# A change to a kernel

A Trainium2 kernel in raw Bass. Each change is traced through the code before it is run; then its result is given, and at the end why.

## The inputs

From the reference program:

~~~python
kernel_name = 'mk_decoder_preln_d2_seqx_r4_2d8516'
~~~

The reference program's inputs, by name, type and shape:

~~~text
x: float32 [32, 128, 256]
ctx_1024: float32 [32, 128, 256]
itok_BxS_8_8191: int32 [32, 128]
itok_BxS2_1_8191: int32 [32, 128]
mask_BxSxS2_if1: int32 [32, 128, 128]
L0_attn_Wq: float32 [256, 256]
L0_attn_bq: float32 [256]
L0_attn_Wl: float32 [256, 64]
L0_attn_bl: float32 [64]
L0_attn_Wk: float32 [64, 256]
L0_attn_bk: float32 [256]
L0_attn_Wv: float32 [64, 256]
L0_attn_bv: float32 [256]
L0_attn_Wo: float32 [256, 256]
L0_attn_bo: float32 [256]
L0_xattn_W_q: float32 [256, 256]
L0_xattn_W_k: float32 [256, 256]
L0_xattn_W_v: float32 [256, 256]
L0_xattn_W_o: float32 [256, 256]
L0_ffn_Wr: float32 [256, 8]
L0_ffn_br: float32 [8]
L0_ffn_W1: float32 [8, 256, 1024]
L0_ffn_b1: float32 [8, 1024]
L0_ffn_W2: float32 [8, 1024, 256]
L0_ffn_b2: float32 [8, 256]
L1_attn_norm1_w: float32 [256]
L1_attn_norm2_w: float32 [256]
L1_attn_in_proj_w: float32 [1280, 256]
L1_attn_out_proj_w: float32 [256, 256]
L1_attn_fc_w: float32 [1024, 256]
L1_attn_proj_w: float32 [256, 1024]
L1_xattn_W_vk: float32 [256, 256]
L1_xattn_b_vk: float32 [256]
L1_xattn_W_lk: float32 [256, 256]
L1_xattn_b_lk: float32 [256]
L1_xattn_W_vv: float32 [256, 256]
L1_xattn_b_vv: float32 [256]
L1_xattn_W_lv: float32 [256, 256]
L1_xattn_b_lv: float32 [256]
L1_ffn_w1: float32 [1024, 256]
L1_ffn_conv_w: float32 [1024, 1, 3]
L1_ffn_conv_b: float32 [1024]
L1_ffn_w2: float32 [256, 1024]
~~~

## The kernel

This version passes the check below. Parts that the changes do not touch are left out, as marked.

~~~python
from contextlib import ExitStack
import numpy as np
import concourse.bass as bass
from concourse import mybir
F32, BF16, I32, U32 = mybir.dt.float32, mybir.dt.bfloat16, mybir.dt.int32, mybir.dt.uint32
ALU = mybir.AluOpType
ACT = mybir.ActivationFunctionType
AX = mybir.AxisListType
P = 128
NB = 32
D = 256
DC = D // P
HEADS = 16
HD = D // HEADS
# ... lines 15 to 17 left out
class Semaphores:
    def __init__(self, nc, ctx, name):
        self.nc, self.ctx, self.name, self.cleared = nc, ctx, name, []
# ... lines 21 to 24 left out
    def kept(self, n):
        return self.nc.alloc_semaphore(f"{self.name}_{n}")
    def clear(self):
        with self.nc.Block() as block:
            @block.gpsimd
            def _(pool):
                numbers = sorted(s.num for s in self.cleared)
                first = 0
                for i, number in enumerate(numbers):
# ... lines 34 to 39 stand in the diff
    def known(self):
        return isinstance(self.n, int)
def wait(eng, sem, batch, per_batch, done):
    value = batch.n * per_batch + done if per_batch != 1 else batch.n + done
    if batch.known() and value <= 0:
        return
    eng.wait_ge(sem, value)
# ... lines 47 to 64 left out
    count = [0]
    def link(instruction):
        count[0] += 1
        instruction.then_inc(sem, 1)
        eng.wait_ge(sem, count[0])
    return link
def first_statistics(nc, ctx, block, x_in, stats, count=NB, name="first"):
    per, buffers = 4, 4
    x_a = ctx.enter_context(nc.sbuf_tensor(f"{name}_x", [P, buffers, per, D], F32))
    loaded = [nc.alloc_semaphore(f"{name}_loaded{i}") for i in range(buffers)]
    done = nc.alloc_semaphore(f"{name}_done")
    @block.sync
    def _(sp):
        for g in range(count // per):
            if g >= buffers:
                sp.wait_ge(done, per * (g - buffers + 1))
            sp.dma_start(x_a[:, g % buffers, :, :], x_in[per * g:per * g + per].rearrange("b t d -> t b d"))\
              .then_inc(loaded[g % buffers], 16)
    @block.vector
    def _(dve):
        for g in range(count // per):
# ... lines 86 to 92 stand in the diff
        diff, var, root, tmp = sb("diff"), sb("var"), sb("root"), sb("tmp")
        dve_step = nc.alloc_semaphore(f"{name}_dve_step")
        var_ready = nc.alloc_semaphore(f"{name}_var_ready")
        root_ready = nc.alloc_semaphore(f"{name}_root_ready")
# ... lines 97 to 99 left out
        def _(dve):
# ... lines 101 to 124 left out
            if rms_scale is not None:
                tt(tmp[:, :], rstd[:, :], rstd[:, :], ALU.mult)
                tt(var[:, :], rms_scale[:, :], tmp[:, :], ALU.mult)
                link(dve.tensor_scalar(var[:, :], var[:, :], rms_eps, None, ALU.add))
                inverse_root(rms_scale[:, :], 2)
# ... lines 130 to 135 stand in the diff
def alibi_rows(nc, ctx, block, q_pos, k_pos, slope_bc, q_rows, k_rows, count=NB):
    def sb(n, shape, dt):
        return ctx.enter_context(nc.sbuf_tensor(f"alibi_{n}", shape, dt))
# ... lines 139 to 144 left out
    loaded, step, stored = (nc.alloc_semaphore(f"alibi_{n}") for n in ("loaded", "step", "stored"))
# ... lines 146 to 160 left out
        link = chained(dve, step)
# ... lines 162 to 166 left out
        for part in range(3):
# ... lines 168 to 173 left out
def latent_weights(nc, ctx, block, w_in, w_out):
    def sb(n, shape):
        return ctx.enter_context(nc.sbuf_tensor(f"latent_{n}", shape, F32))
    def sem(n):
        return nc.alloc_semaphore(f"latent_{n}")
    down, up = sb("down", [LATENT, D]), sb("up", [LATENT, 2 * D])
    bl, bl_rows = sb("bl", [LATENT, 1]), sb("bl_rows", [LATENT, P])
    bk, bv = sb("bk", [P, DC]), sb("bv", [P, D])
# ... lines 182 to 185 left out
    loaded, rows_ready, done, ready, stored = (sem(n) for n in ("loaded", "rows_ready", "done", "ready", "stored"))
    @block.gpsimd
    def _(pool):
        for dst, key in ((down, "down"), (up, "up"), (bl, "bl"), (bk, "bk"), (bv, "bv")):
# ... lines 190 to 197 left out
    def _(pe):
# ... lines 199 to 203 left out
        pe.wait_ge(rows_ready, 1)
        pe.matmul(v_ps[:, 0:D], bl_rows[:, :], up[:, D:2 * D], start=True, stop=True).then_inc(done, 1)
    @block.vector
    def _(dve):
        dve.wait_ge(loaded, 80)
        dve.tensor_copy(bl_rows[:, :], bl[:, :].to_broadcast([LATENT, P])).then_inc(rows_ready, 1)
        dve.wait_ge(done, 1)
# ... lines 211 to 228 stand in the diff
        v_pad = sb("v_pad", [P, 2, HEADS, 32])
# ... lines 230 to 233 left out
        s_ps = ps("scores", [P, QUADS, 4, P])
# ... lines 235 to 241 stand in the diff
        q_done, k_done, v_done = sem("q_done"), sem("k_done"), sem("v_done")
# ... lines 243 to 249 left out
        if cross:
# ... lines 251 to 254 left out
            rows_k = sb("rows_k", [12, 2, HEADS * P], BF16)
            rows_q = sb("rows_q", [12, NB, P], BF16)
            c_loaded = [sem("c_loaded0"), sem("c_loaded1")]
            m_loaded = [sem("m_loaded0"), sem("m_loaded1")]
            k_rows_loaded = [sem("k_rows0"), sem("k_rows1")]
# ... lines 260 to 276 stand in the diff
                    wait(sp, xn_ready, b, 1, -1)
                    sp.dma_start(x_t[:, b.par, :], x_in[b.n]).then_inc(x_loaded[b.par], 16)
                    if cross:
                        wait(sp, ct_done, b, 1, -1)
                        sp.dma_start(c_t[:, b.par, :], ctx_in[b.n]).then_inc(c_loaded[b.par], 16)
# ... lines 282 to 284 left out
                        sp.dma_start(rows_k[0:3, b.par, :], alibi["k"][b.n]).then_inc(k_rows_loaded[b.par], 16)
                    wait(sp, xo_ready, b, 1, -1)
                    sp.dma_start(x_r[:, b.par, :], x_in[b.n]).then_inc(r_loaded[b.par], 16)
# ... lines 288 to 290 left out
        def loaded(eng, sems, b):
            eng.wait_ge(sems[b.par], (b.n + (2 - b.par)) * 8)
# ... lines 293 to 298 stand in the diff
                    wait(pe, diag_ready, b, 1, 1)
                    if cross:
# ... lines 301 to 405 left out
                    values(b1, 3)
# ... lines 407 to 412 stand in the diff
                if j == 0:
                    wait(act, on_ready, b, 1, -1)
                for i in range(4):
                    h = 4 * j + i
                    last = act.activation(probs[:, j, i, :], s_ps[:, j, i, :], ACT.Exp,
                                          bias=neg_max[:, b.par, h:h + 1], scale=1.0,
# ... lines 419 to 447 left out
            pipeline(act, count, 3, step)
# ... lines 449 to 455 stand in the diff
            def maxima(b, j):
# ... lines 457 to 465 left out
            def step(at):
# ... lines 467 to 515 left out
                if b2:
# ... lines 517 to 523 left out
                    dve.bn_stats(stats[:, b2.n, :], x_o[:, b2.par, :]).then_inc(stat_ready, 1)
                if b1:
                    probsT_copy(b1, 3)
                if b0:
                    wait(dve, v_done, b0, 1, 1)
                    wait(dve, pv_done, b0, QUADS, -QUADS)
                    dve.tensor_tensor(v_pad[:, b0.par, :, 0:HD], p_ps[0][:, 0:D].rearrange("p (h d) -> p h d", h=HEADS),
                                      bv[:, :].rearrange("p (h d) -> p h d", h=HEADS), ALU.add)\
                       .then_inc(v_ready, 1)
# ... lines 533 to 539 stand in the diff
                    loaded(pool, r_loaded, b2)
                    pool.tensor_tensor(x_r[:, b2.par, :], x_r[:, b2.par, :], bo[:, :], ALU.add)\
# ... lines 542 to 555 left out
HID = 1024
HC = HID // P
EXPERTS = 8
NEG_INF = -1.0e9
ROUNDER = 12582912.0
PAIR = 4
WIDE = D + 2
ROUTE_STEPS = 24
def expert_tiles(count):
    return 2 * count + EXPERTS - 1
def expert_rows(count):
# ... lines 567 to 573 stand in the diff
        def sb(n, shape, dt=F32, where=None):
            return (where or ctx).enter_context(nc.sbuf_tensor(f"{name}_{n}", shape, dt))
        def ps(n, shape, where):
# ... lines 577 to 583 stand in the diff
        padding = sb("padding", [P, WIDE])
        ones = sb("ones", [P, P], BF16)
        w1_loaded, w2_loaded, b_loaded, r_loaded = sem("w1_loaded"), sem("w2_loaded"), sem("b_loaded"), sem("r_loaded")
        out_begun, padded = sem("out_begun"), sem("padded")
        with ExitStack() as route:
            wr, br, falling = (sb(n, shape, where=route) for n, shape in (
                ("wr", [P, DC, EXPERTS]), ("br", [P, EXPERTS]), ("falling", [P, EXPERTS])))
# ... lines 591 to 597 stand in the diff
            shape = [P, PAIR, EXPERTS]
            logits, equal, rest, place = (sb(n, shape, where=route) for n in ("logits", "equal", "rest", "place"))
            chosen = sb("chosen", shape, BF16, where=route)
            hot, mine = (sb(n, [P, 2, PAIR, EXPERTS], where=route) for n in ("hot", "mine"))
            tops, exps = (sb(n, [P, PAIR, EXPERTS], where=route) for n in ("tops", "exps"))
            key, low, total = (sb(n, [P, PAIR], where=route) for n in ("key", "low", "total"))
# ... lines 604 to 609 left out
            prepared, xn_ready, rows_ready, xt_done, xnT_ready, l_done = (
# ... lines 611 to 614 left out
            def row_free(eng, g):
                if not g.known() or g.n >= 2:
                    eng.wait_ge(scattered[g.par], (g.n - g.par) * 8 * 2 * PAIR)
            with nc.Block() as block:
                @block.sync
                def _(sp):
                    for dst, key_ in ((br, "br"), (falling, "falling"), (before, "before"), (base, "base"),
                                      (ones, "ones"), (token_no, "token_no"), (padding, "padding")):
                        sp.dma_start(dst[:, :], w_dram[key_]).then_inc(r_loaded, 16)
                    sp.dma_start(wr[:, :, :], w_dram["wr"]).then_inc(r_loaded, 16)
# ... lines 625 to 632 stand in the diff
                def _(pe):
                    pe.wait_ge(r_loaded, 16 * 8)
                    pe.wait_ge(prepared, 1)
                    def step(at):
# ... lines 637 to 646 left out
                        if g0:
# ... lines 648 to 654 left out
                            last.then_inc(xt_done, 1)
# ... lines 656 to 661 left out
                    pipeline(pe, pairs, 2, step)
# ... lines 663 to 669 stand in the diff
                                  padding[:, :].unsqueeze(1).to_broadcast([P, EXPERTS, WIDE])).then_inc(padded, 16)
                    loads = [(w[:, :, :, :].rearrange("p a b c -> p (a b c)").rearrange("p (g n) -> p g n", g=pairs),
                              w_dram[key_].rearrange("p a b c -> p (a b c)").rearrange("p (g n) -> p g n", g=pairs), done)
                             for w, key_, done in ((w1, "w1", w1_loaded), (w2, "w2", w2_loaded))]
                    def step(at):
                        g0, g1 = at(0), at(1)
                        if g0:
                            here = slice(g0.n, g0.n + 1) if g0.known() else bass.ds(g0.n, 1)
                            for w_sb, w_in, done in loads:
                                act.dma_start(w_sb[:, here, :], w_in[:, here, :]).then_inc(done, 16)
# ... lines 680 to 698 left out
                def _(dve):
# ... lines 700 to 707 left out
                    def normalise(g):
# ... lines 709 to 719 stand in the diff
                        g0, g1 = at(0), at(1)
                        if g1:
                            done = [0]
                            def link(instruction):
                                done[0] += 1
                                instruction.then_inc(route_step, 1)
                                wait(dve, route_step, g1, ROUTE_STEPS, done[0])
# ... lines 727 to 773 left out
                def _(pool):
# ... lines 775 to 791 left out
                    for par in range(2):
# ... lines 793 to 798 stand in the diff
            token = sb("e_token", [P, 2], I32, where=work)
            xT = sb("e_xT", [P, 2, DC, P], where=work)
            h = sb("e_h", [P, HID], where=work)
# ... lines 802 to 806 left out
            share_ready, scaled = sem("e_share_ready"), sem("e_scaled")
            xt_done, xT_ready, h_done, h_ready, ht_done, hb_ready, hT_ready, y_done, y_ready = (
                sem(f"e_{n}") for n in ("xt_done", "xT_ready", "h_done", "h_ready", "ht_done", "hb_ready",
                                        "hT_ready", "y_done", "y_ready"))
            def expert_of(eng, t):
                column = tile_expert[0:1, t.n:t.n + 1] if t.known() else tile_expert[0:1, bass.ds(t.n, 1)]
                return eng.value_load(column, min_val=0, max_val=EXPERTS - 1)
            with nc.Block() as block:
# ... lines 815 to 830 left out
                def _(pe):
# ... lines 832 to 840 left out
                    def step(at):
# ... lines 842 to 863 left out
                        if t1:
# ... lines 865 to 867 left out
                            for c in range(HC):
                                last = pe.matmul(y_ps[:, 0:D], hT[:, c, :],
                                                 w2[:, bass.ds(e1, 1), c, :].rearrange("p a n -> p (a n)"),
                                                 start=(c == 0), stop=(c == HC - 1))
                            last.then_inc(y_done, 1)
# ... lines 873 to 878 stand in the diff
                            wait(act, xt_done, t0, 1, 1)
# ... lines 880 to 948 left out
    count_ps = ps("count", [P, 512], where)
    loaded, plan_step, counted = (sem(f"plan_{n}") for n in ("loaded", "step", "counted"))
    shape = [1, tiles, EXPERTS]
# ... lines 952 to 987 left out
CHUNK = 64
# ... lines 989 to 995 stand in the diff
            return ctx.enter_context(nc.sbuf_tensor(f"{name}_{n}", shape, dt))
# ... lines 997 to 1007 stand in the diff
            sb(n, [P, 2, DC, P]) for n in ("hT", "h2T", "vT", "kT", "uT", "aT", "gT", "prefix", "inv_prefix",
# ... lines 1009 to 1013 left out
        t_fc = sb("t_fc", [P, 2, 512])
# ... lines 1015 to 1021 stand in the diff
        h_ready, tx_done, hT_ready = sem("h_ready"), sem("tx_done"), sem("hT_ready")
# ... lines 1023 to 1034 left out
        block = ctx.enter_context(nc.Block())
        def loaded(eng, sems, b):
# ... lines 1037 to 1046 stand in the diff
                    wait(sp, h_ready, b0, 1, -1)
                    sp.dma_start(x_t[:, b0.par, :], x_in[b0.n]).then_inc(x_loaded[b0.par], 16)
                if b1:
                    wait(sp, xs_ready, b1, 1, -1)
                    sp.dma_start(x_again[:, b1.par, :], x_in[b1.n]).then_inc(again_loaded[b1.par], 16)
                if b3:
                    wait(sp, xo_ready, b3, 1, 1)
                    sp.dma_start(x_out[b3.n], x_o[:, b3.par, :]).then_inc(stored[b3.par], 16)
# ... lines 1055 to 1058 left out
        def _(pe):
# ... lines 1060 to 1130 left out
                    wait(pe, ag_ready, b0, 1, 0)
                    channels(b0, ag_ps, 3, 2, ag_done)
# ... lines 1133 to 1138 stand in the diff
                    wait(act, h2t_done, b2, 1, 1)
# ... lines 1140 to 1167 left out
                if b0:
# ... lines 1169 to 1172 left out
                    act.activation(gT[:, b0.par, :, :], ag_ps[:, D:2 * D].rearrange("p (c t) -> p c t", c=DC),
                                   ACT.Tanh, scale=0.5).then_inc(ag_ready, 1)
            one_col = ones[:, 0:1]
            act.wait_ge(const_ready, 1)
            pipeline(act, count, 3, step)
# ... lines 1178 to 1184 stand in the diff
                last.then_inc(folded, 1)
            dve.wait_ge(folded, 2)
            STEPS = 9
            def step(at):
# ... lines 1189 to 1196 left out
                if b1:
# ... lines 1198 to 1204 left out
                    for c in range(DC):
                        for s in range(P // CHUNK):
                            part = slice(CHUNK * s, CHUNK * s + CHUNK)
# ... lines 1208 to 1294 left out
        def _(pool):
# ... lines 1296 to 1298 left out
            def step(at):
# ... lines 1300 to 1318 left out
                if b0:
# ... lines 1320 to 1327 left out
                    pool.tensor_tensor(q_r[:, b0.par, :], q_r[:, b0.par, :],
# ... lines 1329 to 1335 stand in the diff
            return ctx.enter_context(nc.sbuf_tensor(f"{name}_{n}", shape, dt))
# ... lines 1337 to 1352 stand in the diff
            sem(n) for n in ("xn_ready", "t_done", "srcT_ready", "vk_done", "vk_ready", "lk_done", "lk_ready",
# ... lines 1354 to 1358 left out
        block = ctx.enter_context(nc.Block())
        def loaded(eng, sems, b):
# ... lines 1361 to 1370 stand in the diff
                    wait(sp, xn_ready, b, 1, -1)
                    sp.dma_start(x_t[:, b.par, :], x_in[b.n]).then_inc(x_loaded[b.par], 16)
                    wait(sp, t_done, b, 1, -1)
                    sp.dma_start(c_t[:, b.par, :], ctx_in[b.n]).then_inc(c_loaded[b.par], 16)
                    wait(sp, xo_ready, b, 1, -1)
                    sp.dma_start(x_r[:, b.par, :], x_in[b.n]).then_inc(r_loaded[b.par], 16)
            pipeline(sp, count, 1, step)
            for par in range(2):
# ... lines 1379 to 1385 stand in the diff
                        last = pe.matmul(bank[:, P * m:P * m + P], w[:, c, P * m:P * m + P],
# ... lines 1387 to 1438 left out
        def _(act):
            def step(at):
                b0, b1 = at(0), at(1)
                if b1:
# ... lines 1443 to 1445 left out
                    act.activation(attn[:, b1.par, :], s_ps[:, 0:P], ACT.Exp, bias=neg_max[:, b1.par:b1.par + 1],
                                   scale=D ** -0.5, accum_out=total[:, b1.par:b1.par + 1]).then_inc(exp_ready, 1)
# ... lines 1448 to 1456 left out
                    act.copy(attnT[:, b1.par, :], at_ps[:, 0:P]).then_inc(attnT_ready, 1)
# ... lines 1458 to 1464 stand in the diff
                    loaded(dve, x_loaded, b0)
                    wait(dve, t_done, b0, 1, -1)
                    dve.tensor_scalar(xn[:, b0.par, :], x_t[:, b0.par, :], mean[:, bass.ds(b0.n, 1)],
                                      rstd[:, bass.ds(b0.n, 1)], ALU.subtract, ALU.mult).then_inc(xn_ready, 1)
# ... lines 1469 to 1501 left out
                if b0:
# ... lines 1503 to 1508 left out
                    dve.tensor_tensor(vv[:, b0.par, :], vv_ps[:, 0:D], b_vv[:, :], ALU.add).then_inc(vv_ready, 1)
            pipeline(dve, count, 3, step)
        @block.gpsimd
        def _(pool):
            def step(at):
                b2 = at(2)
                if b2:
                    wait(pool, xo_ready, b2, 1, 1)
                    pool.dma_start(x_out[b2.n], x_o[:, b2.par, :]).then_inc(stored[b2.par], 16)
# ... lines 1518 to 1524 stand in the diff
            return ctx.enter_context(nc.sbuf_tensor(f"{name}_{n}", shape, dt))
# ... lines 1526 to 1536 stand in the diff
        ones = sb("ones", [P, P])
        w_sum, w_mean, w_inv, factor = sb("w_sum", [P, 2]), sb("w_mean", [P, 2]), sb("w_inv", [P, 2]), sb("factor", [P, 2])
        x_t, x_r, xn, rounded, x_o = (sb(n, [P, 2, D]) for n in ("x_t", "x_r", "xn", "rounded", "x_o"))
# ... lines 1540 to 1549 left out
        q2T = sb("q2T", [P, HC, P], BF16)
        h_ps, z_ps, st_ps = ps("h", [P, 2, 512]), ps("z", [P, 2, 512]), ps("st", [P, 2, 512])
# ... lines 1552 to 1559 stand in the diff
        small, xn_ready, round1_ready, q1_ready, q1t_done, q1T_ready, fac1_ready, f_ready = (
            sem(n) for n in ("small", "xn_ready", "round1_ready", "q1_ready", "q1t_done", "q1T_ready", "fac1_ready",
# ... lines 1562 to 1567 left out
        block = ctx.enter_context(nc.Block())
        def loaded(eng, sems, b):
# ... lines 1570 to 1579 stand in the diff
            def step(at):
                b0, b2, b3 = at(0), at(2), at(3)
                if b0:
                    wait(sp, xn_ready, b0, 1, -1)
                    sp.dma_start(x_t[:, b0.par, :], x_in[b0.n]).then_inc(x_loaded[b0.par], 16)
                if b2:
                    wait(sp, xo_ready, b2, 1, -1)
                    sp.dma_start(x_r[:, b2.par, :], x_in[b2.n]).then_inc(r_loaded[b2.par], 16)
# ... lines 1588 to 1691 left out
        def _(dve):
            done = [0]
            def link(instruction):
                done[0] += 1
                instruction.then_inc(w_step, 1)
                dve.wait_ge(w_step, done[0])
# ... lines 1698 to 1704 stand in the diff
                    link(dve.tensor_tensor(bias[:, :], bias[:, :], bias_p[:, part, :], ALU.subtract))
            dve.sem_inc(bias_ready, 1)
            link(dve.tensor_tensor(diag[:, :, :, :].rearrange("p a c t -> p (a c) t"),
# ... lines 1708 to 1716 stand in the diff
            for i, (w, w_q) in enumerate(((w1, w1_q), (w2, w2_q))):
# ... lines 1718 to 1722 left out
            dve.sem_inc(weights_ready, 1)
            def scales(src, par, floor, peak, stp, inv, fac, factor_col, sem_, b):
                dve.tensor_reduce(peak[:, par:par + 1], src, AX.X if len(src.shape) == 2 else AX.XY, ALU.max,
                                  apply_absolute_value=True).then_inc(sem_, 1)
# ... lines 1727 to 1787 left out
def decoder(nc, ins, scratch, x_out):
    with ExitStack() as ctx:
        def sb(n, shape, dt=F32):
            return ctx.enter_context(nc.sbuf_tensor(n, shape, dt))
        ident, ident_b = sb("ident", [P, P]), sb("ident_b", [P, P], BF16)
        mean, rstd, rms_scale = sb("mean", [P, NB]), sb("rstd", [P, NB]), sb("rms_scale", [P, NB])
        stats = sb("stats", [P, NB, 6])
        consts_loaded = ctx.enter_context(nc.semaphore("consts_loaded"))
        with nc.Block() as block:
            @block.sync
            def _(sp):
                sp.dma_start(ident[:, :], ins["ident"]).then_inc(consts_loaded, 16)
                sp.dma_start(ident_b[:, :], ins["ident_b"]).then_inc(consts_loaded, 16)
                sp.wait_ge(consts_loaded, 32)
        def part(prefix):
            return {n[len(prefix):]: ap for n, ap in {**ins, **scratch}.items() if n.startswith(prefix)}
        x = [ins["x"]] + [scratch[f"x{i}"] for i in range(1, 6)] + [x_out]
        with ExitStack() as opening:
            block = opening.enter_context(nc.Block())
            alibi_rows(nc, opening, block, ins["q_pos"], ins["k_pos"], ins["slope_rows"],
# ... lines 1808 to 1829 stand in the diff
    return v.reshape(-1, P).T
def rows(v):
    return np.broadcast_to(v.reshape(-1), (P, v.size))
def kernel(**inputs):
# ... lines 1834 to 1839 left out
    slope_parts, rest = [], slope
    for _ in range(3):
# ... lines 1842 to 1844 left out
    head_mask = (np.arange(P)[:, None] // HD == np.arange(P // HD)[None, :]).astype(np.float32)
    tiles = expert_tiles(NB)
# ... lines 1847 to 1885 left out
    arrays, ins = {}, {}
    for name, a in lay.items():
        arrays[f"in_{name}"] = np.ascontiguousarray(a)
        ins[name] = nc.dram_tensor(f"in_{name}", list(a.shape), mybir.dt.from_np(a.dtype), kind="ExternalInput").ap()
    def internal(name, shape, dt=F32):
        return nc.dram_tensor(f"dram_{name}", shape, dt, kind="Internal").ap()
    scratch = {f"x{i}": internal(f"x{i}", [NB + (i == 3), P, D]) for i in range(1, 6)}
# ... lines 1893 to 1896 left out
    x_out = nc.dram_tensor("x_out", [NB, P, D], F32, kind="ExternalOutput").ap()
    decoder(nc, ins, scratch, x_out)
    return run_bass_kernel_spmd(nc, [arrays], core_ids=[0]).results[0]["x_out"]
~~~

## The check

Each version is built for the chip and then run in the instruction-level simulator with its race detector on. The run must end, and the outputs must be finite and agree with the reference within bounds. A version can fail by a data race, a semaphore race, a deadlock, NaN or inf, wrong values, a read of memory that it has not written, or a refusal by the build. The simulator fills memory that was never written with NaN and refuses most reads of bytes that still belong to an earlier tile.

## Change 1, to the kernel above

~~~diff
--- before.py
+++ after.py
@@ -34,6 +34,19 @@
                     if i + 1 == len(numbers) or numbers[i + 1] != number + 1:
                         pool.sem_clear(range(numbers[first], number + 1))
                         first = i + 1
+class Weights:
+    def __init__(self, nc, ctx, name, dram, keys):
+        self.dram = {key: dram[key] for key in keys}
+        self.tiles = {key: ctx.enter_context(nc.sbuf_tensor(f"{name}_{key}", list(dram[key].shape), F32)) for key in keys}
+        self.loaded = nc.alloc_semaphore(f"{name}_weights_loaded")
+    def __getitem__(self, key):
+        return self.tiles[key]
+    def start(self, eng):
+        for key, tile in self.tiles.items():
+            dst = tile[:, :, :] if len(tile.shape) == 3 else tile[:, :]
+            eng.dma_start(dst, self.dram[key]).then_inc(self.loaded, 16)
+    def wait(self, eng):
+        eng.wait_ge(self.loaded, 16 * len(self.tiles))
 class Batch:
     def __init__(self, number, parity):
         self.n, self.par = number, parity
@@ -86,7 +99,7 @@
             dve.wait_ge(loaded[g % buffers], 16 * (g // buffers + 1))
             for i in range(per):
                 dve.bn_stats(stats[:, per * g + i, :], x_a[:, g % buffers, i, :]).then_inc(done, 1)
-def norm_scales(nc, name, stats, mean, rstd, rms_scale=None, rms_eps=1e-6, count=NB):
+def norm_scales(nc, name, stats, mean, rstd, rms_scale=None, rms_eps=1e-6, ahead=(), count=NB):
     with ExitStack() as ctx:
         def sb(n):
             return ctx.enter_context(nc.sbuf_tensor(f"{name}_{n}", [P, count], F32))
@@ -130,6 +143,8 @@
                 tt(rms_scale[:, :], rms_scale[:, :], rstd[:, :], ALU.mult)
         @block.scalar
         def _(act):
+            for weights_ahead in ahead:
+                weights_ahead.start(act)
             for turn in range(rounds):
                 act.wait_ge(var_ready, turn + 1)
                 act.activation(root[:, :], var[:, :], ACT.Sqrt).then_inc(root_ready, 1)
@@ -211,18 +226,17 @@
         dve.tensor_copy(both[:, :, :], w_ps[:, :, :]).then_inc(ready, 1)
         dve.tensor_tensor(bk[:, :], k_ps[:, 0:DC], bk[:, :], ALU.add).then_inc(ready, 1)
         dve.tensor_tensor(bv[:, :], v_ps[:, 0:D], bv[:, :], ALU.add).then_inc(ready, 1)
+ATTENTION_WEIGHTS = ("wq", "wk", "wv", "wo", "bq", "bk", "bv", "bo", "head_mask")
 def attention(nc, name, cross, x_in, x_out, ctx_in, mask_in, alibi, stats, mean, rstd, ident,
-              ident_b, w_dram, const, count=NB):
+              ident_b, weights, ahead=(), count=NB):
     with ExitStack() as ctx:
         def sb(n, shape, dt=F32):
             return ctx.enter_context(nc.sbuf_tensor(f"{name}_{n}", shape, dt))
         def ps(n, shape):
             return ctx.enter_context(nc.psum_tensor(f"{name}_{n}", shape, F32))
         sem = Semaphores(nc, ctx, name)
-        wq, wk, wv, wo = (sb(n, [P, DC, D]) for n in ("wq", "wk", "wv", "wo"))
-        bq, bk = sb("bq", [P, DC]), sb("bk", [P, DC])
-        bv, bo = sb("bv", [P, D]), sb("bo", [P, D])
-        head_mask = sb("head_mask", [P, 8])
+        wq, wk, wv, wo, bq, bk, bv, bo, head_mask = (
+            weights[key] for key in ATTENTION_WEIGHTS)
         x_t, x_r, xn, o_n, x_o = (sb(n, [P, 2, D]) for n in ("x_t", "x_r", "xn", "o_n", "x_o"))
         xnT, o_nT, qT, kT = (sb(n, [P, 2, DC, P]) for n in ("xnT", "o_nT", "qT", "kT"))
         k_diag = sb("k_diag", [P, 2, HEADS, P])
@@ -235,7 +249,7 @@
         o_ps = ps("o_ps", [P, QUADS, P])
         b_ps = ps("b_ps", [P, 512])
         p_ps = [ps("p0", [P, 512]), ps("p1", [P, 512])]
-        loaded_w, scaled = sem("loaded_w"), sem("scaled")
+        alibi_loaded, scaled = sem("alibi_loaded"), sem("scaled")
         x_loaded = [sem("x_loaded0"), sem("x_loaded1")]
         r_loaded = [sem("r_loaded0"), sem("r_loaded1")]
         xn_ready, xt_done, xnT_ready = sem("xn_ready"), sem("xt_done"), sem("xnT_ready")
@@ -260,17 +274,12 @@
             ct_done, cT_ready, mask_ready = sem("ct_done"), sem("cT_ready"), sem("mask_ready")
         ctx.callback(sem.clear)
         block = ctx.enter_context(nc.Block())
-        n_w = 9 + (3 if cross else 0)
         @block.sync
         def _(sp):
-            for dst, key in ((wq, "wq"), (wk, "wk"), (wv, "wv"), (wo, "wo")):
-                sp.dma_start(dst[:, :, :], w_dram[key]).then_inc(loaded_w, 16)
-            for dst, key in ((bq, "bq"), (bk, "bk"), (bv, "bv"), (bo, "bo"), (head_mask, "head_mask")):
-                sp.dma_start(dst[:, :], w_dram[key]).then_inc(loaded_w, 16)
             if cross:
-                sp.dma_start(rows_q[:, :, :], alibi["q"]).then_inc(loaded_w, 16)
+                sp.dma_start(rows_q[:, :, :], alibi["q"]).then_inc(alibi_loaded, 16)
                 for par in range(2):
-                    sp.dma_start(rows_k[3:12, par, :], alibi["slopes"]).then_inc(loaded_w, 16)
+                    sp.dma_start(rows_k[3:12, par, :], alibi["slopes"]).then_inc(alibi_loaded, 16)
             def step(at):
                 b = at(0)
                 if b:
@@ -293,6 +302,8 @@
         @block.tensor
         def _(pe):
             pe.wait_ge(scaled, 1)
+            if cross:
+                pe.wait_ge(alibi_loaded, 16 * 3)
             def scores(b, j):
                 if j == 0:
                     wait(pe, q_ready, b, 1, 1)
@@ -407,6 +418,8 @@
             pipeline(pe, count, 3, step)
         @block.scalar
         def _(act):
+            for weights_ahead in ahead:
+                weights_ahead.start(act)
             def exps(b, j):
                 wait(act, max_ready, b, QUADS, j + 1)
                 wait(act, pt_done, b, QUADS, j - 3)
@@ -449,7 +462,7 @@
         @block.vector
         def _(dve):
             dve.memset(v_pad[:, :, :, :], 0.0)
-            dve.wait_ge(loaded_w, 16 * n_w)
+            weights.wait(dve)
             dve.tensor_scalar(wq[:, :, :], wq[:, :, :], HD ** -0.5, None, ALU.mult)
             dve.tensor_scalar(bq[:, :], bq[:, :], HD ** -0.5, None, ALU.mult).then_inc(scaled, 1)
             dve.wait_ge(scaled, 1)
@@ -533,7 +546,7 @@
             pipeline(dve, count, 3, step)
         @block.gpsimd
         def _(pool):
-            pool.wait_ge(loaded_w, 16 * n_w)
+            weights.wait(pool)
             def step(at):
                 b0, b1, b2 = at(0), at(1), at(2)
                 if b2:
@@ -567,7 +580,7 @@
     return (count + 1) * P
 def sorted_rows(count):
     return EXPERTS * expert_rows(count) + EXPERTS * P
-def experts_ffn(nc, x_in, x_out, mean, rstd, ident, w_dram, xg, count=NB):
+def experts_ffn(nc, x_in, x_out, mean, rstd, ident, w_dram, xg, ahead=(), count=NB):
     name = "moe"
     tiles, pairs, part = expert_tiles(count), count // PAIR, expert_rows(count)
     with ExitStack() as ctx:
@@ -577,7 +590,7 @@
             return where.enter_context(nc.psum_tensor(f"{name}_ps_{n}", shape, F32))
         sem = Semaphores(nc, ctx, name)
         w1, w2 = sb("w1", [P, EXPERTS, DC, HID]), sb("w2", [P, EXPERTS, HC, D])
-        b1, b2 = sb("b1", [P, EXPERTS * HC]), sb("b2", [P, EXPERTS * D])
+        b1 = sb("b1", [P, EXPERTS * HC])
         tile_expert, tile_row = sb("tile_expert", [1, tiles], I32), sb("tile_row", [1, tiles], I32)
         pad_row = sb("pad_row", [1, EXPERTS], I32)
         seen = sb("seen", [P, EXPERTS], BF16)
@@ -591,7 +604,6 @@
             before, base = sb("before", [P, P], BF16, where=route), sb("base", [P, EXPERTS], where=route)
             token_no = sb("token_no", [P, count], where=route)
             nothing, numbers = sb("nothing", [P, PAIR], where=route), sb("numbers", [P, 2, PAIR], where=route)
-            x_t = sb("x_t", [P, 2, PAIR, D], where=route)
             xn = sb("xn", [P, 2, PAIR, D], where=route)
             row = sb("row", [P, 2, PAIR, 2, WIDE], where=route)
             xnT = sb("xnT", [P, 2, PAIR, DC, P], where=route)
@@ -625,8 +637,9 @@
                     def step(at):
                         g = at(0)
                         if g:
-                            wait(sp, xn_ready, g, 1, -1)
-                            sp.dma_start(x_t[:, g.par, :, :],
+                            wait(sp, rows_ready, g, 1, -1)
+                            wait(sp, xt_done, g, 1, -1)
+                            sp.dma_start(xn[:, g.par, :, :],
                                          x_in.rearrange("(g r) p d -> g p r d", r=PAIR)[g.n]).then_inc(x_loaded[g.par], 16)
                     pipeline(sp, pairs, 1, step)
                 @block.tensor
@@ -663,7 +676,6 @@
                 @block.scalar
                 def _(act):
                     act.dma_start(b1[:, :], w_dram["b1"]).then_inc(b_loaded, 16)
-                    act.dma_start(b2[:, :], w_dram["b2"]).then_inc(b_loaded, 16)
                     act.wait_ge(r_loaded, 16 * 8)
                     act.dma_start(x_out[count], padding[:, 0:D]).then_inc(out_begun, 16)
                     act.dma_start(xg[EXPERTS * part:EXPERTS * (part + P)].rearrange("(t p) w -> p t w", p=P),
@@ -709,11 +721,9 @@
                         if not g:
                             return
                         dve.wait_ge(x_loaded[g.par], (g.n + (2 - g.par)) * 8)
-                        wait(dve, rows_ready, g, 1, -1)
-                        wait(dve, xt_done, g, 1, -1)
                         for r in range(PAIR):
                             column = bass.ds(g.n * PAIR + r, 1)
-                            last = dve.tensor_scalar(xn[:, g.par, r, :], x_t[:, g.par, r, :], mean[:, column],
+                            last = dve.tensor_scalar(xn[:, g.par, r, :], xn[:, g.par, r, :], mean[:, column],
                                                      rstd[:, column], ALU.subtract, ALU.mult)
                         last.then_inc(xn_ready, 1)
                     def step(at):
@@ -793,6 +803,7 @@
                         pool.wait_ge(scattered[par], 16 * 2 * PAIR * (pairs // 2))
             plan_tiles(nc, route, sb, ps, sem, w_dram, base, seen, ones, pad_row, tile_expert, tile_row, tiles, part)
         with ExitStack() as work:
+            b2 = sb("b2", [P, EXPERTS * D], where=work)
             x_t = sb("e_x_t", [P, 2, WIDE], where=work)
             y, y_s = sb("e_y", [P, 2, D], where=work), sb("e_y_s", [P, 2, D], where=work)
             share, number = sb("e_share", [P, 2], where=work), sb("e_number", [P, 2], where=work)
@@ -873,6 +884,9 @@
                     pipeline(pe, tiles, 2, step)
                 @block.scalar
                 def _(act):
+                    act.dma_start(b2[:, :], w_dram["b2"]).then_inc(b_loaded, 16)
+                    for weights_ahead in ahead:
+                        weights_ahead.start(act)
                     def step(at):
                         t0, t1 = at(0), at(1)
                         if t0:
@@ -989,7 +1003,7 @@
 HC = HID // P
 RMS_EPS = 1e-6
 Q_EPS = float(np.finfo(np.float32).eps)
-def mixer(nc, x_in, x_out, stats, mean, rstd, scale, ident, w_dram, count=NB):
+def mixer(nc, x_in, x_out, stats, mean, rstd, scale, ident, weights, ahead=(), count=NB):
     name = "mix"
     with ExitStack() as ctx:
         def sb(n, shape, dt=F32):
@@ -997,11 +1011,8 @@
         def ps(n, shape):
             return ctx.enter_context(nc.psum_tensor(f"{name}_{n}", shape, F32))
         sem = Semaphores(nc, ctx, name)
-        w_in = sb("w_in", [P, DC, 5 * D])
-        w_out = sb("w_out", [P, DC, D])
-        w_fc = sb("w_fc", [P, DC, HID])
-        w_pr = sb("w_pr", [P, HC, D])
-        norm1, norm2 = sb("norm1", [P, DC]), sb("norm2", [P, DC])
+        w_in, w_out, w_fc, w_pr, norm1, norm2 = (
+            weights[key] for key in ("w_in", "w_out", "w_fc", "w_pr", "norm1", "norm2"))
         x_t, x_again, x_ln, h_n, x_1, x_s, h2_n, x_o, junk = (
             sb(n, [P, 2, D]) for n in ("x_t", "x_again", "x_ln", "h_n", "x_1", "x_s", "h2_n", "x_o", "junk"))
         hT, h2T, vT, kT, uT, aT, gT, prefix, inv_prefix, accT, memT, zT, yT = (
@@ -1015,7 +1026,7 @@
         sT = sb("sT", [P, 2, HC, P])
         f_ps = [ps("f0", [P, 512]), ps("f1", [P, 512])]
         kv_ps, ag_ps, q_ps, t_ps, o_ps, m_ps = (ps(n, [P, 512]) for n in ("kv", "ag", "q", "t", "o", "m"))
-        loaded_w, folded, const_ready = sem("loaded_w"), sem("folded"), sem("const_ready")
+        folded, const_ready = sem("folded"), sem("const_ready")
         x_loaded = [sem("x_loaded0"), sem("x_loaded1")]
         again_loaded = [sem("again_loaded0"), sem("again_loaded1")]
         stored = [sem.kept("stored0"), sem.kept("stored1")]
@@ -1037,10 +1048,6 @@
             eng.wait_ge(sems[b.par], (b.n + (2 - b.par)) * 8)
         @block.sync
         def _(sp):
-            for dst, key in ((w_in, "w_in"), (w_out, "w_out"), (w_fc, "w_fc"), (w_pr, "w_pr")):
-                sp.dma_start(dst[:, :, :], w_dram[key]).then_inc(loaded_w, 16)
-            for dst, key in ((norm1, "norm1"), (norm2, "norm2")):
-                sp.dma_start(dst[:, :], w_dram[key]).then_inc(loaded_w, 16)
             def step(at):
                 b0, b1, b3 = at(0), at(1), at(3)
                 if b0:
@@ -1133,6 +1140,8 @@
             pipeline(pe, count, 4, step)
         @block.scalar
         def _(act):
+            for weights_ahead in ahead:
+                weights_ahead.start(act)
             def step(at):
                 b0, b1, b2 = at(0), at(1), at(2)
                 if b2:
@@ -1178,7 +1187,7 @@
         @block.vector
         def _(dve):
             dve.memset(ones[:, :], 1.0).then_inc(const_ready, 1)
-            dve.wait_ge(loaded_w, 16 * 6)
+            weights.wait(dve)
             for c in range(DC):
                 dve.tensor_scalar(w_in[:, c, :], w_in[:, c, :], norm1[:, c:c + 1], None, ALU.mult)
                 last = dve.tensor_scalar(w_fc[:, c, :], w_fc[:, c, :], norm2[:, c:c + 1], None, ALU.mult)
@@ -1329,7 +1338,7 @@
                                        consts[:, 0:1].to_broadcast([P, HEADS]), ALU.pow)\
                         .then_inc(qr_ready, 1)
             pipeline(pool, count, 3, step)
-def cross_values(nc, x_in, x_out, ctx_in, stats, mean, rstd, ident, w_dram, count=NB):
+def cross_values(nc, x_in, x_out, ctx_in, stats, mean, rstd, ident, weights, count=NB):
     name = "xv"
     with ExitStack() as ctx:
         def sb(n, shape, dt=F32):
@@ -1337,16 +1346,14 @@
         def ps(n):
             return ctx.enter_context(nc.psum_tensor(f"{name}_ps_{n}", [P, 512], F32))
         sem = Semaphores(nc, ctx, name)
-        w_vk, w_lk, w_vv, w_lv = (sb(n, [P, DC, D]) for n in ("w_vk", "w_lk", "w_vv", "w_lv"))
-        b_vk, b_lk = sb("b_vk", [P, DC]), sb("b_lk", [P, DC])
-        b_vv, b_lv = sb("b_vv", [P, D]), sb("b_lv", [P, D])
+        w_vk, w_lk, w_vv, w_lv, b_vk, b_lk, b_vv, b_lv = (
+            weights[key] for key in ("w_vk", "w_lk", "w_vv", "w_lv", "b_vk", "b_lk", "b_vv", "b_lv"))
         x_t, c_t, x_r, xn, vv, lv, x_o = (sb(n, [P, 2, D]) for n in ("x_t", "c_t", "x_r", "xn", "vv", "lv", "x_o"))
         srcT = sb("srcT", [P, 2, 2 * DC, P])
         vkT, lkT = sb("vkT", [P, 2, DC, P]), sb("lkT", [P, 2, DC, P])
         attn, attnT = sb("attn", [P, 2, P]), sb("attnT", [P, 2, P])
         neg_max, total, inv = sb("neg_max", [P, 2]), sb("total", [P, 2]), sb("inv", [P, 2])
         t_ps, vk_ps, lk_ps, vv_ps, s_ps, at_ps, l_ps, o_ps = (ps(n) for n in ("t", "vk", "lk", "vv", "s", "at", "l", "o"))
-        loaded_w = sem("loaded_w")
         x_loaded, c_loaded, r_loaded = ([sem(f"{n}{i}") for i in range(2)] for n in ("x_loaded", "c_loaded", "r_loaded"))
         stored = [sem.kept("stored0"), sem.kept("stored1")]
         xn_ready, t_done, srcT_ready, vk_done, vk_ready, lk_done, lk_ready, vv_done, vv_ready = (
@@ -1361,10 +1368,6 @@
             eng.wait_ge(sems[b.par], (b.n + (2 - b.par)) * 8)
         @block.sync
         def _(sp):
-            for dst, key in ((w_vk, "w_vk"), (w_lk, "w_lk"), (w_vv, "w_vv"), (w_lv, "w_lv")):
-                sp.dma_start(dst[:, :, :], w_dram[key]).then_inc(loaded_w, 16)
-            for dst, key in ((b_vk, "b_vk"), (b_lk, "b_lk"), (b_vv, "b_vv"), (b_lv, "b_lv")):
-                sp.dma_start(dst[:, :], w_dram[key]).then_inc(loaded_w, 16)
             def step(at):
                 b = at(0)
                 if b:
@@ -1379,7 +1382,7 @@
                 sp.wait_ge(stored[par], 16 * (count // 2))
         @block.tensor
         def _(pe):
-            pe.wait_ge(loaded_w, 16 * 8)
+            weights.wait(pe)
             def channels(b, bank, w, chunk0, done):
                 for m in range(DC):
                     for c in range(DC):
@@ -1458,7 +1461,7 @@
             pipeline(act, count, 2, step)
         @block.vector
         def _(dve):
-            dve.wait_ge(loaded_w, 16 * 8)
+            weights.wait(dve)
             def step(at):
                 b0, b1, b2 = at(0), at(1), at(2)
                 if b0:
@@ -1518,7 +1521,7 @@
             pipeline(pool, count, 3, step)
 MAGIC = 12582912.0
 TAPS = 3
-def quantised_ffn(nc, x_in, x_out, mean, rstd, ident, ident_b, w_dram, count=NB):
+def quantised_ffn(nc, x_in, x_out, mean, rstd, ident, ident_b, weights, count=NB):
     name = "qf"
     with ExitStack() as ctx:
         def sb(n, shape, dt=F32):
@@ -1526,11 +1529,9 @@
         def ps(n, shape, dt=F32):
             return ctx.enter_context(nc.psum_tensor(f"{name}_ps_{n}", shape, dt))
         sem = Semaphores(nc, ctx, name)
-        w1, w2 = sb("w1", [P, DC * HID]), sb("w2", [P, HC * D])
+        w1, w2, conv_w, bias = (weights[key] for key in ("w1", "w2", "conv_w", "conv_b"))
         w1_q, w2_q = sb("w1_q", [P, DC, HID], BF16), sb("w2_q", [P, HC, D], BF16)
-        conv_w = sb("conv_w", [P, TAPS, HC])
         diag = sb("diag", [P, TAPS, HC, P])
-        bias = sb("bias", [1, HID])
         bias_p = sb("bias_p", [1, 3, HID], BF16)
         bias3 = sb("bias3", [3, HID], BF16)
         ones3 = sb("ones3", [3, P], BF16)
@@ -1552,8 +1553,8 @@
         q2_ps = ps("q2", [P, HC, P], BF16)
         m_ps = ps("m", [P, 512])
         f_ps, q1_ps, o_ps = m_ps[:, 0:P], m_ps[:, P:P + D], m_ps[:, 0:D]
-        loaded_w, w_step, sums_ready, sum_done, weights_ready, bias_ready, bias_stacked, pads_ready = (
-            sem(n) for n in ("loaded_w", "w_step", "sums_ready", "sum_done", "weights_ready", "bias_ready",
+        w_step, sums_ready, sum_done, weights_ready, bias_ready, bias_stacked, pads_ready = (
+            sem(n) for n in ("w_step", "sums_ready", "sum_done", "weights_ready", "bias_ready",
                              "bias_stacked", "pads_ready"))
         x_loaded, r_loaded = ([sem(f"{n}{i}") for i in range(2)] for n in ("x_loaded", "r_loaded"))
         stored = [sem.kept("stored0"), sem.kept("stored1")]
@@ -1570,10 +1571,6 @@
             eng.wait_ge(sems[b.par], (b.n + (2 - b.par)) * 8)
         @block.sync
         def _(sp):
-            sp.dma_start(w1[:, :], w_dram["w1"]).then_inc(loaded_w, 16)
-            sp.dma_start(w2[:, :], w_dram["w2"]).then_inc(loaded_w, 16)
-            sp.dma_start(conv_w[:, :, :], w_dram["conv_w"]).then_inc(loaded_w, 16)
-            sp.dma_start(bias[:, :], w_dram["conv_b"]).then_inc(loaded_w, 16)
             sp.wait_ge(bias_ready, 1)
             for part in range(3):
                 sp.dma_start(bias3[part:part + 1, :], bias_p[:, part, :]).then_inc(bias_stacked, 16)
@@ -1698,7 +1695,10 @@
             link(dve.memset(ones[:, :], 1.0))
             link(dve.memset(ones3[:, :], 1.0))
             link(dve.memset(h_pad[:, :, :, :], 0.0))
-            dve.wait_ge(loaded_w, 16 * 4)
+            weights.wait(dve)
+            link(dve.tensor_reduce(w_sum[:, 0:1], w1[:, :], AX.X, ALU.add, apply_absolute_value=True))
+            link(dve.tensor_reduce(w_sum[:, 1:2], w2[:, :], AX.X, ALU.add, apply_absolute_value=True))
+            dve.sem_inc(sums_ready, 1)
             for part in range(3):
                 link(dve.tensor_copy(bias_p[:, part, :], bias[:, :]))
                 if part < 2:
@@ -1708,9 +1708,6 @@
                                    ident[:, :].unsqueeze(1).to_broadcast([P, TAPS * HC, P]),
                                    conv_w[:, :, :].rearrange("p a c -> p (a c)").unsqueeze(2).to_broadcast([P, TAPS * HC, P]),
                                    ALU.mult))
-            link(dve.tensor_reduce(w_sum[:, 0:1], w1[:, :], AX.X, ALU.add, apply_absolute_value=True))
-            link(dve.tensor_reduce(w_sum[:, 1:2], w2[:, :], AX.X, ALU.add, apply_absolute_value=True))
-            dve.sem_inc(sums_ready, 1)
             dve.wait_ge(sum_done, 1)
             link(dve.tensor_scalar(w_mean[:, :], m_ps[:, 0:2], 1.0 / (D * HID), 1e-5, ALU.mult, ALU.max))
             link(dve.reciprocal(w_inv[:, :], w_mean[:, :]))
@@ -1808,22 +1805,29 @@
                        scratch["alibi_q"], scratch["alibi_k"])
             latent_weights(nc, opening, block, part("latent_"), part("self_"))
             first_statistics(nc, opening, block, x[0], stats)
-        norm_scales(nc, "norm0", stats, mean, rstd)
-        attention(nc, "self", False, x[0], x[1], None, None, None, stats, mean, rstd, ident, ident_b, part("self_"), None)
-        norm_scales(nc, "norm1", stats, mean, rstd)
-        attention(nc, "cross", True, x[1], x[2], ins["ctx"], ins["mask"],
-                  dict(q=scratch["alibi_q"], k=scratch["alibi_k"], slopes=ins["slope_parts"]),
-                  stats, mean, rstd, ident, ident_b, part("cross_"), None)
+        with ExitStack() as early:
+            self_w = Weights(nc, early, "self", part("self_"), ATTENTION_WEIGHTS)
+            cross_w = Weights(nc, early, "cross", part("cross_"), ATTENTION_WEIGHTS)
+            norm_scales(nc, "norm0", stats, mean, rstd, ahead=[self_w])
+            attention(nc, "self", False, x[0], x[1], None, None, None, stats, mean, rstd, ident, ident_b,
+                      self_w, ahead=[cross_w])
+            norm_scales(nc, "norm1", stats, mean, rstd)
+            attention(nc, "cross", True, x[1], x[2], ins["ctx"], ins["mask"],
+                      dict(q=scratch["alibi_q"], k=scratch["alibi_k"], slopes=ins["slope_parts"]),
+                      stats, mean, rstd, ident, ident_b, cross_w)
         norm_scales(nc, "norm2", stats, mean, rstd)
-        experts_ffn(nc, x[2], x[3], mean, rstd, ident, part("moe_"), scratch["sorted_x"])
+        mix_w = Weights(nc, ctx, "mix", part("mix_"), ("w_in", "w_out", "w_fc", "w_pr", "norm1", "norm2"))
+        experts_ffn(nc, x[2], x[3], mean, rstd, ident, part("moe_"), scratch["sorted_x"], ahead=[mix_w])
         with ExitStack() as joined:
             first_statistics(nc, joined, joined.enter_context(nc.Block()), x[3], stats, name="joined")
         norm_scales(nc, "norm3", stats, mean, rstd, rms_scale=rms_scale)
-        mixer(nc, x[3], x[4], stats, mean, rstd, rms_scale, ident, part("mix_"))
+        vis_w = Weights(nc, ctx, "vis", part("vis_"), ("w_vk", "w_lk", "w_vv", "w_lv", "b_vk", "b_lk", "b_vv", "b_lv"))
+        q_w = Weights(nc, ctx, "q", part("q_"), ("w1", "w2", "conv_w", "conv_b"))
+        mixer(nc, x[3], x[4], stats, mean, rstd, rms_scale, ident, mix_w, ahead=[vis_w, q_w])
         norm_scales(nc, "norm4", stats, mean, rstd)
-        cross_values(nc, x[4], x[5], ins["ctx"], stats, mean, rstd, ident, part("vis_"))
+        cross_values(nc, x[4], x[5], ins["ctx"], stats, mean, rstd, ident, vis_w)
         norm_scales(nc, "norm5", stats, mean, rstd)
-        quantised_ffn(nc, x[5], x[6], mean, rstd, ident, ident_b, part("q_"))
+        quantised_ffn(nc, x[5], x[6], mean, rstd, ident, ident_b, q_w)
 def by_chunks(w):
     return w.reshape(w.shape[0] // P, P, w.shape[1]).transpose(1, 0, 2)
 def column(v):
~~~

### Trace

1. Hunks in order.
   - New class `Weights`: one SBUF tile per key, one `{name}_weights_loaded` semaphore, `start` and `wait`.
   - `norm_scales`, `attention`, `experts_ffn` and `mixer` take `ahead` and start those loads on the scalar queue.
   - `attention`: nine tiles come from `weights`. `loaded_w` goes, `alibi_loaded` covers three DMAs, and the PE gains a wait.
   - `experts_ffn`: route `x_t` is dropped, `xn` is loaded and normalised in place, and `b2` moves to `work` along with its DMA.
   - `mixer`, `cross_values`, `quantised_ffn`: tiles come from `weights`, SP loads are removed, and waits are replaced.
   - `quantised_ffn`: the two absolute sums and `sums_ready` move ahead of the bias split.
   - `decoder`: `early` holds self and cross weights; `mix_w`, `vis_w` and `q_w` live in `ctx`.

2. Shapes and names. Does `list(dram[key].shape)` match the removed tiles? The old copies filled `wq[:, :, :]`, `bq[:, :]`, `w1[:, :]`, `conv_w[:, :, :]` and `bias[:, :]` from the same DRAM keys. `start` chooses three indices for rank 3 and two otherwise. `bias` is `[1, HID]`, rank 2. All copies are F32 to F32 on the scalar HWDGE queue, so no cast is involved. The name `self_wq` recurs only where `attention` no longer allocates it; `mix_w_in`, `vis_w_vk` and `q_w1` do not meet the printed names under `mix_`, `xv_` and `qf_`. Closed.

3. Self weights. `self_w` is allocated after `opening` exits, and `self_w.start(act)` runs in norm0's block: nine DMAs, 144 increments. DVE and Pool in attention run `eng.wait_ge(self.loaded, 16 * len(self.tiles))`, which is 144. Can the earlier load read DRAM `self_wk` before the latent projection stores it? `latent_weights` runs inside the opening block, and the load comes after that block. Its `stored` wait lies in left-out lines; the printed order puts the read after the producing block has ended.

4. Attention consumers. PE reads `wq`, `wk`, `wv` after `pe.wait_ge(scaled, 1)`. The increment on `bq` follows DVE's wait for all 144 increments. Pool has its own wait before reading `bo`. ACT receives matmul results that already depend on PE. For cross, SP issues `rows_q` and two `rows_k[3:12, par, :]` copies, giving 48; PE waits `16 * 3`. SP waits on nothing before them, so PE cannot block their start. In the self call no DMA uses `alibi_loaded` and no wait is emitted.

5. Cross weights. `cross_w.start(act)` writes tiles held by `early` throughout self attention; self attention's tiles and norm1's tiles are allocated while these are live, so there is no overlap. Cross attention waits for 144 on a different semaphore. `Semaphores.clear` clears only runs of numbers in `self.cleared`; its gap test starts a new range when `number + 1` is absent. Weight semaphores come from `nc.alloc_semaphore` and are not cleared mid-load. Each counts once and is never reused.

6. In-place `xn`, eight groups (32/4). Old DVE waits `rows_ready >= g-1` and `xt_done >= g-1` now stand on SP before the copy into `xn[:, g.par]`.
   - g=0: values -1, no wait. g=1: value 0, no wait.
   - g=2: both counts must reach 1, so group 0 has been transposed and used for its rows. Slot 0 is then overwritten.
   - g=5: both must reach 4, so group 3, the last user of slot 1, is finished. g=7: both reach 6, so group 5 is finished.

   DVE waits `x_loaded[par]` at `(g+2-par)*8`: g=0 gives 16, g=2 gives 32, g=7 gives 64. Those equal 16 times the loads made in that parity. Two in-flight copies cannot share one count, because g+2 is issued only after group g has been consumed.

7. Does moving the wait create a cycle? SP's load of group 2 needs rows of group 0, which need only `xn` of group 0. DVE formerly held the same two waits before normalising the same group, so nothing later has become a prerequisite of something earlier. The `tensor_scalar` reads and writes exactly the same addresses; the overlap hazard for two-port VectorE modes that the Trainium skill describes is for a partial, shifted overlap, and there is no shift here. PE reads after `xn_ready`. Closed.

8. `b2`. It is allocated after `route` closes and loaded first on ACT in the expert block, 16 on `b_loaded`. With `b1` that makes 32, the same final total. The waiting line is left out. `b2` is an expert bias, and no printed route line reads it. A routing wait for 32 would be fatal, but none is printed.

9. Space at the tight point, MoE routing with `mix_w` resident. Bytes per partition:
   - `mix_w`: 10240+2048+8192+8192+8+8 = 28688.
   - Decoder constants and statistics: 512+256+384+768 = 1920.
   - Persistent MoE: 65536+65536+256+284+284+32+16+1032+256 = 133232.
   - Printed route: wr, br, falling, before, base, token_no, nothing and numbers 592; xn 8192; row 16512; xnT 8192; the four score tiles 512; chosen 64; hot and mine 512; tops and exps 256; key, low and total 48; sum 34880.

   Together 198720 of about 212992 usable, leaving 14272 for left-out route and plan tiles. A plan tile `[1, 71, 8]` in F32 costs 2272, so about six fit. With `x_t` and `b2` still present the sum would be 215104, so the two removals are what make room. Their unseen count prevents an exact total.

10. Other space. Expert work adds `b2` 8192 and small tiles in place of the 34880 of route. Mixer carries `vis_w` 10256 and `q_w` 8192+8192+96+4096 = 20576 on top of `mix_w`; its large printed tiles (18432, 26624, 4096, 8192) stay far below the limit. Contexts close in stack order: `mix_w` precedes MoE, and `vis_w` and `q_w` follow norm3.

11. Mixer and cross values. `mix_w.start` gives 96; DVE waits 96 before folding norms in place, and `folded` follows. `vis_w` gives 128; both PE and DVE wait 128. `q_w` gives 64; DVE waits 64 before reading `bias` and `w1`. The loads sit on ACT before its pipeline and need no wait there, since the blocks that used those bytes have ended and no printed block writes them meanwhile.

12. Reordered sums. `ones` is set under `link` first, then `w1` and `w2` reductions write separate `w_sum` columns, each waited by `link`, before `dve.sem_inc(sums_ready, 1)`. Could PE wait for the bias first? Both `sums_ready` and `bias_ready` are raised before `dve.wait_ge(sum_done, 1)`, so either PE order proceeds. `link` counts by execution order, so the `w_step` values remain consistent.

13. Weighing. The riskiest new access is the copy into `xn`; `wait(sp, rows_ready, g, 1, -1)` with the matching `xt_done` wait closes it. The residual risks are routing space and the unseen `b_loaded` wait. No printed line yields a failure; the forecast is a pass.

Verdict before the run: it passes the check (chance of passing: 80 in 100).

### Result

The version passed the check.

## Why change 1 passed

A near version was refused by the build:

~~~text
AssertionError: ran out of SBUF while allocating tensor moe_xnT (dt.float32[128, 2, 4, 2, 128]); need 8192B, have 7200B (base=222144, top=229344)
  line 1903, in kernel: decoder(nc, ins, scratch, x_out)
  line 1821, in decoder: experts_ffn(nc, x[2], x[3], mean, rstd, ident, part("moe_"), scratch["sorted_x"], ahead=[mix_w])
  line 610, in experts_ffn: xnT = sb("xnT", [P, 2, PAIR, DC, P], where=route)
  line 588, in sb: return (where or ctx).enter_context(nc.sbuf_tensor(f"{name}_{n}", shape, dt))
~~~

From that version to this one (the hunks that bear on the fault; 2 others are left out):

~~~diff
--- before.py
+++ after.py
@@ -591,5 +591,5 @@
         sem = Semaphores(nc, ctx, name)
         w1, w2 = sb("w1", [P, EXPERTS, DC, HID]), sb("w2", [P, EXPERTS, HC, D])
-        b1, b2 = sb("b1", [P, EXPERTS * HC]), sb("b2", [P, EXPERTS * D])
+        b1 = sb("b1", [P, EXPERTS * HC])
         tile_expert, tile_row = sb("tile_expert", [1, tiles], I32), sb("tile_row", [1, tiles], I32)
         pad_row = sb("pad_row", [1, EXPERTS], I32)
@@ -605,5 +605,4 @@
             token_no = sb("token_no", [P, count], where=route)
             nothing, numbers = sb("nothing", [P, PAIR], where=route), sb("numbers", [P, 2, PAIR], where=route)
-            x_t = sb("x_t", [P, 2, PAIR, D], where=route)
             xn = sb("xn", [P, 2, PAIR, D], where=route)
             row = sb("row", [P, 2, PAIR, 2, WIDE], where=route)
@@ -639,6 +638,7 @@
                         g = at(0)
                         if g:
-                            wait(sp, xn_ready, g, 1, -1)
-                            sp.dma_start(x_t[:, g.par, :, :],
+                            wait(sp, rows_ready, g, 1, -1)
+                            wait(sp, xt_done, g, 1, -1)
+                            sp.dma_start(xn[:, g.par, :, :],
                                          x_in.rearrange("(g r) p d -> g p r d", r=PAIR)[g.n]).then_inc(x_loaded[g.par], 16)
                     pipeline(sp, pairs, 1, step)
@@ -723,9 +722,7 @@
                             return
                         dve.wait_ge(x_loaded[g.par], (g.n + (2 - g.par)) * 8)
-                        wait(dve, rows_ready, g, 1, -1)
-                        wait(dve, xt_done, g, 1, -1)
                         for r in range(PAIR):
                             column = bass.ds(g.n * PAIR + r, 1)
-                            last = dve.tensor_scalar(xn[:, g.par, r, :], x_t[:, g.par, r, :], mean[:, column],
+                            last = dve.tensor_scalar(xn[:, g.par, r, :], xn[:, g.par, r, :], mean[:, column],
                                                      rstd[:, column], ALU.subtract, ALU.mult)
                         last.then_inc(xn_ready, 1)
@@ -807,4 +804,5 @@
             plan_tiles(nc, route, sb, ps, sem, w_dram, base, seen, ones, pad_row, tile_expert, tile_row, tiles, part)
         with ExitStack() as work:
+            b2 = sb("b2", [P, EXPERTS * D], where=work)
             x_t = sb("e_x_t", [P, 2, WIDE], where=work)
             y, y_s = sb("e_y", [P, 2, D], where=work), sb("e_y_s", [P, 2, D], where=work)
~~~

The tight spot is SBUF during routing, where `mix_w` is resident beside `w1` and `w2`. The near version still held `x_t` among the route tiles and `b2` in the whole-function scope. Its message gives base=222144 and top=229344, so 7200 bytes were left for the 8192 of `xnT`, 992 too few.

Two edits free 16384 bytes: the `x_t` line goes, at 2·4·256·4 = 8192, and `b2 = sb("b2", [P, EXPERTS * D], where=work)` takes its 8192 after `route` has closed. By subtraction `xnT` then has 23584 bytes. The rule is the allocator's, shown by the message. Whether one of the edits alone would do is not run.

Dropping `x_t` makes the copy land in `xn` itself, so the copy must not start before the slot's last readers finish. `wait(sp, rows_ready, g, 1, -1)` and `wait(sp, xt_done, g, 1, -1)` now stand on SP before `sp.dma_start(xn[:, g.par, :, :],`. Group 2 needs both counts at 1, group 7 both at 6: the same slot's previous group is done. DVE then waits on `x_loaded` before normalising in place over exactly the same addresses. No run shows the kernel without those two waits.

On a chip. No chip run of this version is shown, and a pass in the simulator leaves that open.

The trace in hindsight. The forecast was right. Step 9 decided the space and steps 6 and 7 the in-place tile. Step 9's 198720 and 215104 recount correctly, and its comparison with 212992 agrees with the outcome. The printed tiles before `xnT` in the near version add to 205520, which is 16624 below the message's base; a 16384-byte reserve at the bottom would likely explain nearly all of it.

The pass settles, for the simulator, step 9's doubt over unseen route and plan tiles and step 8's over the unseen `b_loaded` wait. Step 3 rested on a left-out `stored` wait, and step 6 on the left-out increment of `rows_ready` and on the left-out transposes before the printed `last.then_inc(xt_done, 1)`. Step 10's mixer total was only partial.

To carry over. When weights are loaded a stage early, add their bytes to the fullest moment of the stage they now overlap. If a staging tile is removed to make room, check that the waits on the readers of the tile now loaded in place move to the queue that issues the load.
